# A change to a kernel

A Trainium2 kernel in raw Bass for eight cores. Each change is traced through the code before it is run; then its result is given, and at the end why.

## The inputs

From the reference program:

~~~python
kernel_name = 'mk_seq_preln_d1_jaxref_2048_250bc4'
def setup_inputs(seed: int = 0):
    np.random.seed(seed)
    _w = jnp.asarray
    def _L0_attn_setup():
        import jax, jax.numpy as jnp
        import numpy as np
        N_HEADS = 16
        N_KV_HEADS = 4
        HEAD_DIM = 128
        D_MODEL = 2048
        SINK = 4
        WINDOW = 256
        B, T = (2, 2048)
        def _sink_window_mask(t: int) -> jnp.ndarray:
            pos = jnp.arange(t)
            q = pos[:, None]
            k = pos[None, :]
            return (k <= q) & ((k < SINK) | (k >= q - WINDOW + 1))
        def _masked_softmax(scores: jnp.ndarray, mask: jnp.ndarray) -> jnp.ndarray:
            floor = jnp.finfo(scores.dtype).min
            ms = jnp.where(mask, scores, floor)
            row_max = jnp.max(ms, axis=-1, keepdims=True)
            row_max = jnp.where(jnp.isfinite(row_max), row_max, jnp.zeros_like(row_max))
            ex = jnp.exp(ms - row_max) * mask.astype(scores.dtype)
            denom = jnp.maximum(jnp.sum(ex, axis=-1, keepdims=True), 1e-09)
            return ex / denom
        key = jax.random.key(seed)
        k0, k1, k2, k3, k4 = jax.random.split(key, 5)
        s = 1.0 / np.sqrt(D_MODEL)
        return {'x': jax.random.normal(k0, (B, T, D_MODEL), dtype=jnp.float32), 'wq': jax.random.normal(k1, (N_HEADS * HEAD_DIM, D_MODEL), dtype=jnp.float32) * s, 'wk': jax.random.normal(k2, (N_KV_HEADS * HEAD_DIM, D_MODEL), dtype=jnp.float32) * s, 'wv': jax.random.normal(k3, (N_KV_HEADS * HEAD_DIM, D_MODEL), dtype=jnp.float32) * s, 'wo': jax.random.normal(k4, (D_MODEL, N_HEADS * HEAD_DIM), dtype=jnp.float32) * s}
    _L0_attn_in = _L0_attn_setup()
    def _L0_ffn_setup():
        import jax, jax.numpy as jnp
        import numpy as np
        HIDDEN = 2048
        INTER = 5632
        B, S = (2, 2048)
        def _ternary(key, shape):
            return jax.random.randint(key, shape, -1, 2).astype(jnp.float32)
        key = jax.random.key(seed)
        ks = jax.random.split(key, 7)
        x = jax.random.normal(ks[0], (B, S, HIDDEN), dtype=jnp.float32)
        gate_w = _ternary(ks[1], (INTER, HIDDEN))
        up_w = _ternary(ks[2], (INTER, HIDDEN))
        down_w = _ternary(ks[3], (HIDDEN, INTER))
        gate_s = jax.random.uniform(ks[4], (INTER,), minval=0.01, maxval=0.1, dtype=jnp.float32)
        up_s = jax.random.uniform(ks[5], (INTER,), minval=0.01, maxval=0.1, dtype=jnp.float32)
        down_s = jax.random.uniform(ks[6], (HIDDEN,), minval=0.01, maxval=0.1, dtype=jnp.float32)
        return {'x': x, 'gate_w': gate_w, 'up_w': up_w, 'down_w': down_w, 'gate_s': gate_s, 'up_s': up_s, 'down_s': down_s}
    _L0_ffn_in = _L0_ffn_setup()
    _d = {
        "L0_attn_x": _L0_attn_in["x"],
        "L0_attn_wq": _L0_attn_in["wq"],
        "L0_attn_wk": _L0_attn_in["wk"],
        "L0_attn_wv": _L0_attn_in["wv"],
        "L0_attn_wo": _L0_attn_in["wo"],
        "L0_ffn_gate_w": _L0_ffn_in["gate_w"],
        "L0_ffn_up_w": _L0_ffn_in["up_w"],
        "L0_ffn_down_w": _L0_ffn_in["down_w"],
        "L0_ffn_gate_s": _L0_ffn_in["gate_s"],
        "L0_ffn_up_s": _L0_ffn_in["up_s"],
        "L0_ffn_down_s": _L0_ffn_in["down_s"],
    }
    _x0 = _d["L0_attn_x"]
    _d["L0_attn_x"] = jax.random.normal(jax.random.fold_in(jax.random.key(seed), 1), (4, 4096, 2048), dtype=_x0.dtype)
    del _x0
    return _d
~~~

## The kernel

This version passes the check below. Parts that the changes do not touch are left out, as marked.

~~~python
import contextlib
import math
import ml_dtypes
import numpy as np
import concourse.bass as bass
import concourse.mybir as mybir
from concourse.bass_utils import run_bass_kernel_spmd
F32 = mybir.dt.float32
BF16 = mybir.dt.bfloat16
AF = mybir.ActivationFunctionType
ALU = mybir.AluOpType
AX = mybir.AxisListType
D = 2048
DC = 16
NH = 16
NKV = 4
HD = 128
INTER = 5632
IC = 44
TOK = 2048
NT = 16
HALO = 256
SINK = 4
BUF_T = HALO + TOK + SINK
NBT = 19
BT_PAD = 2320
NQI = 16
SPAN = 1024
NSPAN = 2
# ... lines 30 to 32 left out
EPS = 1e-5
def _make_mask(core):
    h = core % 2
    base = h * TOK
# ... lines 37 to 49 left out
    for qi in range(NQI):
        for j in range(SINK):
            if h == 0 and (128 * qi) <= (HALO + j) < (128 * qi + 384):
                continue
# ... lines 54 to 56 left out
def _prep_lhsT(w, oc):
    return np.ascontiguousarray(w.reshape(oc, 128, DC, 128).transpose(0, 3, 2, 1))
def _prep_wvt(wv):
    return np.ascontiguousarray(
        np.ascontiguousarray(wv.T).reshape(DC, 128, 512).transpose(1, 0, 2))
# ... lines 62 to 67 left out
UNITS = NQI * NKV
def _rows(b):
    return SINK if b == NB - 1 else 128
def build_nc():
    nc = bass.Bass("TRN2", target_bir_lowering=False)
    dxo = nc.dram_tensor("xo", [TOK, D], F32, kind="ExternalInput").ap()
    dxh = nc.dram_tensor("xh", [HALO, D], F32, kind="ExternalInput").ap()
    dxs = nc.dram_tensor("xs", [SINK, D], F32, kind="ExternalInput").ap()
    dmask = nc.dram_tensor("mask", [NQI, 128, SC_N], F32, kind="ExternalInput").ap()
    dwqt = nc.dram_tensor("wqt", [16, 128, DC, 128], F32, kind="ExternalInput").ap()
    dwkt = nc.dram_tensor("wkt", [4, 128, DC, 128], F32, kind="ExternalInput").ap()
    dwvt = nc.dram_tensor("wvt", [128, DC, 512], F32, kind="ExternalInput").ap()
    dwot = nc.dram_tensor("wot", [4, 128, 16, 512], F32, kind="ExternalInput").ap()
    dgt = nc.dram_tensor("gt", [IC, 128, DC, 128], F32, kind="ExternalInput").ap()
    dut = nc.dram_tensor("ut", [IC, 128, DC, 128], F32, kind="ExternalInput").ap()
    ddnt = nc.dram_tensor("dnt", [4, 11, 128, 4, 512], F32, kind="ExternalInput").ap()
    dgs = nc.dram_tensor("gsc", [128, IC], F32, kind="ExternalInput").ap()
    dus = nc.dram_tensor("usc", [128, IC], F32, kind="ExternalInput").ap()
    ddsb = nc.dram_tensor("dsb", [128, D], F32, kind="ExternalInput").ap()
# ... lines 87 to 93 stand in the diff
        assert off + SB_BASE + size <= 229376, (name, off + size)
        return nc.alloc_sbuf_tensor_at(name, shape, dtype,
                                       offset=off + SB_BASE).ap()
    idf = sb("idf", 0, [128, 128], F32)
    stats = sb("stats", 512, [128, 24], F32)
# ... lines 99 to 112 stand in the diff
    xnst = [sb(f"xnst_{i}", 129664 + 8192 * i, [128, D], F32)
            for i in range(2)]
    wkt_sb = sb("wkt_sb", 146048, [128, 4, DC, 128], BF16)
    wvt_sb = sb("wvt_sb", 162432, [128, DC, 512], BF16)
    wqb = [sb(f"wqb_{i}", 178816 + 4096 * i, [128, DC, 128], BF16)
           for i in range(2)]
    wot_sb = [sb(f"wot{g}", off, [128, 16, 512], BF16)
              for g, off in enumerate((178816, 140800, 157184, 195200))]
    exb = [sb(f"ex_{i}", 69696 + 800 * i, [128, 392], BF16)
           for i in range(4)]
    prb = [sb(f"pr_{i}", 198336 + 1568 * i, [128, 392], F32)
           for i in range(4)]
    ptb = [sb(f"pt_{i}", 204608 + 4096 * i, [128, 4, 4, 128], BF16)
           for i in range(2)]
# ... lines 127 to 155 stand in the diff
    def a_src(b):
        if b < 2:
            return dxh[128 * b:128 * b + 128]
        if b < 18:
            return dxo[128 * (b - 2):128 * (b - 2) + 128]
        return dxs
    def kgroup(g):
# ... lines 163 to 179 stand in the diff
    st_neg = [stats[:, 8 + i:9 + i] for i in range(4)]
# ... lines 181 to 190 stand in the diff
    c_ld = sem("c_ld")
    wk_ld, wv_ld = sem("wk_ld"), sem("wv_ld")
    x_ld = [sem(f"x_ld{i}") for i in range(3)]
    sum_done, sq_done, stat_done = sem("sum_done"), sem("sq_done"), sem("stat_done")
    sd_done, rs_done, xn_done = sem("sd_done"), sem("rs_done"), sem("xn_done")
    tp_done, xt_act, xt_dve = sem("tp_done"), sem("xt_act"), sem("xt_dve")
    vp_done, v_done = sem("vp_done"), sem("v_done")
    kp_done, k_done = sem("kp_done"), sem("k_done")
    wq_ld = [sem(f"wq_ld{i}") for i in range(2)]
    qp_done, q_done = sem("qp_done"), sem("q_done")
    wo_ld = [sem(f"wo_ld{i}") for i in range(4)]
    mk_ld = [sem(f"mk_ld{i}") for i in range(2)]
    sc_done, mask_done, max_done = sem("sc_done"), sem("mask_done"), sem("max_done")
# ... lines 204 to 224 stand in the diff
        e.dma_start(out=gs_sb, in_=dgs).then_inc(c_ld, 16)
        e.dma_start(out=us_sb, in_=dus).then_inc(c_ld, 16)
        for b in range(NB):
            if b >= 3:
                e.wait_ge(xn_done, b - 2)
            e.dma_start(out=xbuf[b % 3][0:_rows(b), :],
                        in_=a_src(b)).then_inc(x_ld[b % 3], 16)
        for qi in range(NQI):
            if qi < 2:
                e.wait_ge(qp_done, 64)
# ... lines 235 to 301 stand in the diff
        e.dma_start(out=wvt_sb, in_=dwvt, max_dma_last_dim=8192).then_inc(wv_ld, 16)
        for hc in range(16):
            if hc < 2:
                e.wait_ge(xn_done, 18)
            else:
                e.wait_ge(qp_done, 4 * (hc - 1))
            e.dma_start(out=wqb[hc % 2], in_=dwqt[hc],
                        max_dma_last_dim=8192).then_inc(wq_ld[hc % 2], 16)
        e.wait_ge(qp_done, 64)
        e.dma_start(out=wot_sb[0], in_=dwot[0],
                    max_dma_last_dim=8192).then_inc(wo_ld[0], 16)
        for g in range(1, 4):
            if g == 1:
                e.wait_ge(sc_done, 4 * UNITS)
            if g == 3:
# ... lines 317 to 341 stand in the diff
            if s <= NB + 1:
                b = s - 2
                rw = _rows(b)
                e.wait_ge(xn_done, b + 1)
                for hf in range(4):
                    if b >= 1:
                        e.wait_ge(xt_dve if hf % 2 else xt_act, 2 * (b - 1) + hf // 2 + 1)
                    for c in range(4):
                        o = 128 * (4 * hf + c)
                        ins = e.transpose(out=ph(4 + hf)[:, 128 * c:128 * c + rw],
                                          in_=xnst[b % 2][0:rw, o:o + 128],
                                          identity=idf[0:rw, 0:rw])
                    ins.then_inc(tp_done, 1)
            if s < 3:
                continue
# ... lines 357 to 364 left out
            for dc in range(DC):
                ins = e.matmul(ph(b % 2)[0:rw, :],
                               lhsT=xnT[:, dc, 128 * b:128 * b + rw],
                               rhs=wvt_sb[:, dc, :],
                               start=(dc == 0), stop=(dc == DC - 1))
            ins.then_inc(vp_done, 1)
            if b % 4 == 3 or b == NB - 1:
# ... lines 372 to 375 left out
                for hc in range(4):
                    if 4 * g + hc >= 2:
                        e.wait_ge(k_done, 4 * g + hc - 1)
                    for dc in range(DC):
                        ins = e.matmul(ph(2 + hc % 2)[:, 0:ng],
                                       lhsT=wkt_sb[:, hc, dc, :],
                                       rhs=xnT[:, dc, g0:g0 + ng],
                                       start=(dc == 0), stop=(dc == DC - 1))
                    ins.then_inc(kp_done, 1)
        for hc in range(16):
            e.wait_ge(wq_ld[hc % 2], 16 * (hc // 2 + 1))
            for g in range(4):
# ... lines 388 to 390 left out
                for dc in range(DC):
                    ins = e.matmul(ph(4 + n % 2), lhsT=wqb[hc % 2][:, dc, :],
                                   rhs=xnT[:, dc, HALO + 512 * g:HALO + 512 * g + 512],
                                   start=(dc == 0), stop=(dc == DC - 1))
                ins.then_inc(qp_done, 1)
        def p_transposes(u, j):
            n = 4 * u + j
            e.wait_ge(pr_done, n + 1)
            if n >= 2:
                e.wait_ge(pt_done, 2 * (n - 1))
            for s in range(3):
                e.transpose(out=ph(6 + j % 2)[:, 128 * s:128 * s + 128],
                            in_=prb[j][:, 128 * s:128 * s + 128], identity=idf)
            e.transpose(out=ph(6 + j % 2)[0:4, 384:512], in_=prb[j][:, 384:SC_N],
                        identity=idf).then_inc(ptp_done, 1)
        def p_times_v(u):
            qi, kv = divmod(u, NKV)
            bank = ph(4 + u % 2)
# ... lines 409 to 414 left out
            e.matmul(bank, lhsT=vtm[0:4, 18, kv, :], rhs=ptb[u % 2][0:4, 3, :, :],
                     start=False, stop=True).then_inc(pv_done, 1)
# ... lines 417 to 419 left out
        for u in range(UNITS):
            qi, kv = divmod(u, NKV)
            for j in range(4):
                if u:
                    p_transposes(u - 1, j)
                    e.wait_ge(ex_done, 4 * (u - 1) + j + 1)
                q = qall[:, 4 * kv + j, 128 * qi:128 * qi + 128]
                e.matmul(ph(j)[:, 0:384], lhsT=q, rhs=kfm[:, kv, 128 * qi:128 * qi + 384],
                         start=True, stop=True)
                e.matmul(ph(j)[:, 384:SC_N], lhsT=q, rhs=kfm[:, kv, 2304:2308],
                         start=True, stop=True).then_inc(sc_done, 1)
            if u:
                p_times_v(u - 1)
# ... lines 433 to 513 stand in the diff
            if s < NB:
                e.wait_ge(x_ld[s % 3], 16 * (s // 3 + 1))
                e.reduce_sum(st1(s, 0), xbuf[s % 3][0:_rows(s), :], AX.X,
                             negate=True).then_inc(sum_done, 1)
            if 1 <= s <= NB:
                b = s - 1
                nm, sq, mn, m2, ve, var, sd, rs = (st1(b, i) for i in range(8))
                nb = var
                e.wait_ge(sum_done, b + 1)
                e.tensor_scalar_mul(mn, nm, 1.0 / D).then_inc(stat_done, 1)
                e.wait_ge(sq_done, b + 1)
                e.tensor_scalar(ve, sq, 1.0 / D, EPS, ALU.mult, ALU.add).then_inc(stat_done, 1)
# ... lines 526 to 530 left out
                e.reciprocal(rs, sd).then_inc(rs_done, 1)
# ... lines 532 to 536 left out
                e.tensor_scalar(xnst[b % 2][0:_rows(b), :], xbuf[b % 3][0:_rows(b), :],
                                rs, nb, ALU.mult, ALU.add).then_inc(xn_done, 1)
            if s >= 2:
                b = s - 2
                for hf in (1, 3):
                    e.wait_ge(tp_done, 4 * b + hf + 1)
                    view = ph(4 + hf).rearrange("p (c q) -> p c q", c=4)[:, :, 0:_rows(b)]
                    e.tensor_copy(xnT[:, 4 * hf:4 * hf + 4, 128 * b:128 * b + _rows(b)],
                                  view).then_inc(xt_dve, 1)
        for n in range(64):
            hc, g = divmod(n, 4)
            e.wait_ge(qp_done, n + 1)
            e.tensor_scalar_mul(qall[:, hc, 512 * g:512 * g + 512], ph(4 + n % 2),
                                QSCALE).then_inc(q_done, 1)
        for u in range(UNITS):
            qi = u // NKV
            for j in range(4):
# ... lines 554 to 557 left out
                e.tensor_add(ph(j)[:, 0:SC_N], ph(j)[:, 0:SC_N],
                             mkb[qi % 2]).then_inc(mask_done, 1)
                e.wait_ge(mask_done, n + 1)
                e.reduce_max(st_neg[j], ph(j)[:, 0:SC_N], AX.X,
                             negate=True).then_inc(max_done, 1)
            for j in range(4):
                n = 4 * u + j
                e.wait_ge(ex_done, n + 1)
                e.tensor_scalar_max(st_den[j], st_sum[j], 1e-9).then_inc(nrm_done, 1)
                e.wait_ge(nrm_done, 2 * n + 1)
                e.reciprocal(st_rec[j], st_den[j]).then_inc(nrm_done, 1)
                e.wait_ge(nrm_done, 2 * n + 2)
                if u:
# ... lines 571 to 606 stand in the diff
                    e.wait_ge(silu_done, n + 1)
# ... lines 608 to 636 stand in the diff
            e.wait_ge(vp_done, b + 1)
            e.copy(vtm[0:_rows(b), b, :, :],
                   ph(b % 2)[0:_rows(b), :].rearrange("p (k h) -> p k h", k=NKV)
                   ).then_inc(v_done, 1)
            if b % 4 == 3 or b == NB - 1:
                g0, ng = kgroup(b // 4)
                for hc in range(4):
                    e.wait_ge(kp_done, 4 * (b // 4) + hc + 1)
                    e.copy(kfm[:, hc, g0:g0 + ng],
                           ph(2 + hc % 2)[:, 0:ng]).then_inc(k_done, 1)
        for s in range(NB + 3):
            if s < NB:
# ... lines 649 to 653 left out
                e.activation(ajunk[0:_rows(s), :], xbuf[s % 3][0:_rows(s), :], AF.Square,
                             accum_out=st1(s, 1)).then_inc(sq_done, 1)
            if 1 <= s <= NB:
                b = s - 1
                e.wait_ge(stat_done, 4 * b + 4)
                e.activation(st1(b, 6), st1(b, 5), AF.Sqrt).then_inc(sd_done, 1)
            if 2 <= s <= NB + 1:
                b = s - 2
                for hf in (0, 2):
                    e.wait_ge(tp_done, 4 * b + hf + 1)
                    view = ph(4 + hf).rearrange("p (c q) -> p c q", c=4)[:, :, 0:_rows(b)]
                    e.copy(xnT[:, 4 * hf:4 * hf + 4, 128 * b:128 * b + _rows(b)],
# ... lines 666 to 668 left out
        def pt_out(u, j):
            n = 4 * u + j
            bank = ph(6 + j % 2)
            if u >= 2:
                e.wait_ge(pv_done, u - 1)
            e.wait_ge(ptp_done, n + 1)
            e.copy(ptb[u % 2][:, 0:3, j, :],
                   bank[:, 0:384].rearrange("p (s q) -> p s q", s=3)).then_inc(pt_done, 1)
            e.copy(ptb[u % 2][0:4, 3, j, :], bank[0:4, 384:512]).then_inc(pt_done, 1)
        def ao_out(u):
            qi, kv = divmod(u, NKV)
            e.wait_ge(pv_done, u + 1)
            e.copy(aoall[:, 4 * kv:4 * kv + 4, 128 * qi:128 * qi + 128],
                   ph(4 + u % 2).rearrange("p (j q) -> p j q", j=4)).then_inc(ao_done, 1)
        for u in range(UNITS):
# ... lines 684 to 686 left out
            for j in range(4):
                n = 4 * u + j
                e.wait_ge(max_done, n + 1)
                if u:
                    e.wait_ge(pr_done, n - 3)
                e.activation(exb[j][:, 0:SC_N], ph(j)[:, 0:SC_N], AF.Exp, bias=st_neg[j],
                             accum_out=st_sum[j]).then_inc(ex_done, 1)
            if u:
                ao_out(u - 1)
# ... lines 696 to 770 stand in the diff
        blk.scalar(scalar)
        blk.sync(sync)
        blk.gpsimd(gpsimd)
    stack.close()
    return nc
_NC_CACHE = None
def kernel(L0_attn_x, L0_attn_wq, L0_attn_wk, L0_attn_wv, L0_attn_wo,
# ... lines 778 to 791 left out
    shared = {
# ... lines 793 to 796 left out
        "gt": _prep_lhsT(gw, IC),
        "ut": _prep_lhsT(uw, IC),
        "dnt": _prep_dnt(dw),
        "gsc": np.ascontiguousarray(gs.reshape(IC, 128).T),
        "usc": np.ascontiguousarray(us.reshape(IC, 128).T),
        "dsb": np.ascontiguousarray(np.broadcast_to(ds, (128, D))),
        "ide": np.eye(128, dtype=np.float32),
        "cst": np.ascontiguousarray(np.broadcast_to(
            np.array([1.0 / D, EPS, -1.0, 0.0], np.float32), (128, 4))),
    }
    in_maps = []
    for core in range(8):
        s, h = core // 2, core % 2
        m = dict(shared)
        m["xo"] = np.ascontiguousarray(x[s, h * TOK:(h + 1) * TOK])
        m["xh"] = np.ascontiguousarray(
            x[s, 1792:2048] if h == 1 else x[s, 0:HALO])
        m["xs"] = np.ascontiguousarray(x[s, 0:SINK])
        m["mask"] = _make_mask(core)
        in_maps.append(m)
    if _NC_CACHE is None:
        _NC_CACHE = build_nc()
    res = run_bass_kernel_spmd(_NC_CACHE, in_maps, core_ids=list(range(8)))
    out = np.empty((4, 4096, D), dtype=np.float32)
    for core in range(8):
        s, h = core // 2, core % 2
        out[s, h * TOK:(h + 1) * TOK] = res.results[core]["out"]
    return out
~~~

## The check

Each version is built for the chip and then run in the instruction-level simulator with its race detector on. The run must end, and the outputs must be finite and agree with the reference within bounds. A version can fail by a data race, a semaphore race, a deadlock, NaN or inf, wrong values, a read of memory that it has not written, or a refusal by the build. The simulator fills memory that was never written with NaN and refuses most reads of bytes that still belong to an earlier tile.

## Change 1, to the kernel above

~~~diff
--- before.py
+++ after.py
@@ -87,7 +87,8 @@
     dide = nc.dram_tensor("ide", [128, 128], F32, kind="ExternalInput").ap()
     dcst = nc.dram_tensor("cst", [128, 4], F32, kind="ExternalInput").ap()
     dout = nc.dram_tensor("out", [TOK, D], F32, kind="ExternalOutput").ap()
-    dx1 = nc.dram_tensor("x1spill", [TOK, D], BF16, kind="Internal").ap()
+    dx1 = nc.dram_tensor("x1spill", [TOK, D], F32, kind="Internal").ap()
+    dxn2 = nc.dram_tensor("xn2spill", [8, 128, D], BF16, kind="Internal").ap()
     SB_BASE = 16512
     def sb(name, off, shape, dtype):
         size = int(np.prod(shape[1:])) * (4 if dtype == F32 else 2)
@@ -99,14 +100,14 @@
     gs_sb = sb("gs_sb", 608, [128, IC], F32)
     us_sb = sb("us_sb", 800, [128, IC], F32)
     cst_sb = sb("cst_sb", 992, [128, 4], F32)
-    xnT = sb("xnT", 1024, [128, DC, BT_PAD], BF16)
+    xnT = sb("xnT", 1024, [128, DC, BUF_T], BF16)
+    idb = sb("idb", 74880, [128, 128], BF16)
+    bnst = sb("bnst", 75136, [128, 4, 6], F32)
     aoall = sb("aoall", 1024, [128, NH, TOK], BF16)
-    xbuf2 = [sb(f"xb2_{i}", 66560 + 4096 * i, [128, 1024], F32)
-             for i in range(2)]
     h_a = sb("h_a", 1024, [128, 36, SPAN], BF16)
     kfm = sb("kfm", 75264, [128, NKV, BT_PAD], BF16)
     vtm = sb("vtm", 93824, [128, NBT, NKV, HD], BF16)
-    x1_sb = sb("x1", 75264, [128, NT, D], BF16)
+    x1b = [sb(f"x1_{i}", 75264 + 8192 * i, [128, D], F32) for i in range(3)]
     qall = sb("qall", 113280, [128, NH, TOK], BF16)
     xbuf = [sb(f"xb_{i}", off, [128, D], F32)
             for i, off in enumerate((113280, 121472, 178816))]
@@ -127,29 +128,21 @@
     mkb = [sb(f"mk_{i}", 66560 + 1568 * i, [128, SC_N], F32)
            for i in range(2)]
     h_b = sb("h_b", 140800, [128, 8, SPAN], BF16)
-    xn2T = sb("xn2T", 157184, [128, DC, SPAN], BF16)
-    dsb_sb = sb("dsb_sb", 157184, [128, D], F32)
-    gub = [sb(f"gub_{i}", 189952 + 4096 * i, [128, DC, 128], BF16)
-           for i in range(4)]
-    dnb = [sb(f"dnb_{i}", off, [128, 4, 512], BF16)
-           for i, off in enumerate((189952, 194048, 206336))]
-    dnf = [sb(f"dnf_{i}", off, [128, D], F32)
-           for i, off in enumerate((165376, 177664))]
-    gf = [[sb(f"gf_{s}{j}", 75264 + 32768 * s + 8192 * j, [128, D], F32)
-           for j in range(2)] for s in range(2)]
-    x1r = [[sb(f"x1r_{s}{j}", 75264 + 32768 * s + 4096 * j,
-               [128, 4, 512], BF16) for j in range(2)]
-           for s in range(2)]
-    osb = [sb(f"osb_{i}", 198144 + 4096 * i, [128, 512], F32)
-           for i in range(2)]
-    xnst2 = sb("xnst2", 206336, [128, 1024], F32)
-    lnjunk = sb("lnjunk", 173568, [128, 1024], F32)
+    xn2T = sb("xn2T", 99840, [128, 8, DC, 128], BF16)
+    xn2 = [sb(f"xn2_{i}", 132608 + 4096 * i, [128, D], BF16) for i in range(2)]
+    xn2s = [sb(f"xn2s_{i}", 66560 + 4096 * i, [128, D], BF16) for i in range(2)]
+    wring = [sb(f"wr_{i}", off, [128, D], BF16) for i, off in enumerate(
+        [173568] + [157184 + 4096 * k for k in range(4)] + [178816 + 4096 * k for k in range(4)])]
+    dsb_sb = sb("dsb_sb", 83456, [128, D], F32)
+    silub = [sb(f"silu_{i}", 195200 + 2048 * i, [128, 512], F32) for i in range(2)]
+    x1r = [sb(f"x1r_{i}", 199296 + 2048 * i, [128, 512], F32) for i in range(4)]
+    osb = [sb(f"osb_{i}", 132608 + 2048 * i, [128, 512], F32) for i in range(4)]
     ajunk = sb("ajunk", 187008, [128, D], F32)
-    silub = sb("silub", 210432, [128, 512], F32)
     pbt = [nc.alloc_psum_tensor(f"pb{i}", [128, 1024], F32).ap()
            for i in range(4)]
     def ph(i):
         return pbt[i // 2][:, 512 * (i % 2):512 * (i % 2) + 512]
+    tps = pbt[3].bitcast(BF16)
     nc.const_aps.register(F32, 1.0 / D, cst_sb[:, 0:1])
     nc.const_aps.register(F32, EPS, cst_sb[:, 1:2])
     nc.const_aps.register(F32, -1.0, cst_sb[:, 2:3])
@@ -163,17 +156,25 @@
         return 512 * g, min(512, BUF_T - 512 * g)
     def h_ap(i):
         return h_a[:, i, :] if i < 36 else h_b[:, i - 36, :]
-    def dn_slot(ci):
-        if ci % 2:
-            return 1
-        return 0 if (ci // 2) % 2 == 0 else 2
-    def wait_dn_used(e, sp, ci):
-        if ci % 11 == 10:
-            e.wait_ge(dp_done, 32 * sp + 8 * (ci // 11 + 1))
+    NW = 2 * IC + 44
+    NSLOT = len(wring)
+    def w_source(n):
+        m = n % NW
+        if m >= 2 * IC:
+            ci = m - 2 * IC
+            return ddnt[ci // 11, ci % 11].rearrange("p k h -> p (k h)")
+        return (dut if m % 2 else dgt)[m // 2].rearrange("p c h -> p (c h)")
+    def wait_w_loaded(e, n):
+        e.wait_ge(w_ld[n % NSLOT], 16 * (n // NSLOT + 1))
+    def wait_w_used(e, n):
+        sp, m = divmod(n, NW)
+        if m < 2 * IC:
+            e.wait_ge(up_done if m % 2 else gp_done, 2 * IC * sp + 2 * (m // 2 + 1))
+        elif (m - 2 * IC) % 11 == 10:
+            e.wait_ge(dp_done, 32 * sp + 8 * ((m - 2 * IC) // 11 + 1))
         else:
+            ci = m - 2 * IC
             e.wait_ge(d_used, 40 * sp + ci - ci // 11 + 1)
-    def ln2_slot(sp, ci):
-        return (ci - 4) // 4 if sp == 0 and 4 <= ci < 36 and ci % 4 == 0 else None
     def st1(b, i):
         o = 8 * (b % 2) + i
         return stats[0:_rows(b), o:o + 1]
@@ -181,10 +182,9 @@
     st_sum = [stats[:, 12 + i:13 + i] for i in range(4)]
     st_den = [stats[:, 16 + i:17 + i] for i in range(4)]
     st_rec = [stats[:, 20 + i:21 + i] for i in range(4)]
-    w_nm, w_sq, w_sq2, w_sqt, w_mn, w_m2, w_sd, w_ve = (
-        stats[:, 16 + i:17 + i] for i in range(8))
-    f_rs = [stats[:, 2 * t:2 * t + 1] for t in range(8)]
-    f_nb = [stats[:, 2 * t + 1:2 * t + 2] for t in range(8)]
+    l2_mv = [stats[:, 8 * i:8 * i + 2] for i in range(2)]
+    l2_sd, l2_rs, l2_nb = ([stats[:, 8 * i + k:8 * i + k + 1] for i in range(2)]
+                           for k in (2, 3, 4))
     stack = contextlib.ExitStack()
     def sem(name):
         return stack.enter_context(nc.semaphore(name))
@@ -204,21 +204,20 @@
     ex_done, nrm_done, pr_done = sem("ex_done"), sem("nrm_done"), sem("pr_done")
     ptp_done, pt_done = sem("ptp_done"), sem("pt_done")
     pv_done, ao_done = sem("pv_done"), sem("ao_done")
-    x2_ld = [sem(f"x2_ld{i}") for i in range(2)]
-    op_done, x1_done, spilled = sem("op_done"), sem("x1_done"), sem("spilled")
-    l2_sum, l2_chain, l2_rs, l2_fin = sem("l2_sum"), sem("l2_chain"), sem("l2_rs"), sem("l2_fin")
-    xn2_done, tp2_done, xt2_done = sem("xn2_done"), sem("tp2_done"), sem("xt2_done")
-    g_ld = [sem(f"g_ld{i}") for i in range(2)]
-    g_cast, u_ld = sem("g_cast"), [sem(f"u_ld{i}") for i in range(2)]
+    id_done = sem("id_done")
+    x2_ld = [sem(f"x2_ld{i}") for i in range(3)]
+    op_done, x1_done, x1_st = sem("op_done"), sem("x1_done"), [sem(f"x1_st{i}") for i in range(3)]
+    bn_done, mv_done, sd2_done = sem("bn_done"), sem("mv_done"), sem("sd2_done")
+    rs2_done, nb2_done, xn2_done = sem("rs2_done"), sem("nb2_done"), sem("xn2_done")
+    tp2_done, xt2_done = sem("tp2_done"), sem("xt2_done")
+    xn2_st, xn2_ld = [sem(f"xn2_st{i}") for i in range(2)], sem("xn2_ld")
+    w_ld = [sem(f"w_ld{i}") for i in range(NSLOT)]
     gp_done, up_done = sem("gp_done"), sem("up_done")
     silu_done, h_done = sem("silu_done"), sem("h_done")
-    ds_ld = sem("ds_ld")
-    dc_ld = [sem(f"dc_ld{i}") for i in range(2)]
-    df_ld = [sem(f"df_ld{i}") for i in range(2)]
-    d_cast, d_used = sem("d_cast"), sem("d_used")
-    xr_ld = [sem(f"xr_ld{i}") for i in range(2)]
+    ds_ld, d_used = sem("ds_ld"), sem("d_used")
+    xr_ld = [sem(f"xr_ld{i}") for i in range(4)]
     dp_done, om_done, oa_done = sem("dp_done"), sem("om_done"), sem("oa_done")
-    out_st = [sem(f"out_st{i}") for i in range(2)]
+    out_st = [sem(f"out_st{i}") for i in range(4)]
     def sync(e):
         e.dma_start(out=cst_sb, in_=dcst).then_inc(c_ld, 16)
         e.dma_start(out=idf, in_=dide).then_inc(c_ld, 16)
@@ -235,67 +234,58 @@
             else:
                 e.wait_ge(mask_done, 16 * (qi - 1))
             e.dma_start(out=mkb[qi % 2], in_=dmask[qi]).then_inc(mk_ld[qi % 2], 16)
+        def x1_store(t):
+            e.wait_ge(x1_done, 4 * (t + 1))
+            e.dma_start(out=dx1[128 * t:128 * t + 128, :],
+                        in_=x1b[t % 3]).then_inc(x1_st[t % 3], 16)
+        def xn2_store(t):
+            e.wait_ge(xt2_done, t + 1)
+            e.dma_start(out=dxn2[t - 8], in_=xn2s[t % 2]).then_inc(xn2_st[t % 2], 16)
         for t in range(NT):
-            for half in range(2):
-                if t == 0:
-                    e.wait_ge(pr_done, 4 * UNITS)
-                else:
-                    e.wait_ge(x1_done, 4 * (t - 1) + 2 * half + 2)
-                e.dma_start(out=xbuf2[half],
-                            in_=dxo[128 * t:128 * t + 128,
-                                    1024 * half:1024 * half + 1024]
-                            ).then_inc(x2_ld[half], 16)
-            if t >= 1 and (t - 1) % 8 < 4:
-                e.wait_ge(x1_done, 4 * t)
-                e.dma_start(out=dx1[128 * (t - 1):128 * t, :],
-                            in_=x1_sb[:, t - 1, :]).then_inc(spilled, 16)
+            if t == 0:
+                e.wait_ge(pv_done, UNITS)
+                e.wait_ge(pr_done, 4 * UNITS)
+            if t >= 3:
+                e.wait_ge(xn2_done, t - 2)
+                e.wait_ge(x1_st[t % 3], 16 * (t // 3))
+            e.dma_start(out=x1b[t % 3],
+                        in_=dxo[128 * t:128 * t + 128, :]).then_inc(x2_ld[t % 3], 16)
+            if t >= 1:
+                x1_store(t - 1)
+            if t >= 10:
+                xn2_store(t - 2)
+        x1_store(NT - 1)
+        xn2_store(NT - 2)
+        xn2_store(NT - 1)
+        e.wait_ge(xn2_done, NT)
+        e.wait_ge(x1_st[1], 16 * 5)
+        e.dma_start(out=dsb_sb, in_=ddsb).then_inc(ds_ld, 16)
+        e.wait_ge(x1_st[0], 16 * 6)
+        e.wait_ge(x1_st[2], 16 * 5)
+        def out_tile(n):
+            dmg, t = (n // 8) % 4, 8 * (n // 32) + n % 8
+            return slice(128 * t, 128 * t + 128), slice(512 * dmg, 512 * dmg + 512)
+        def x1_reload(n):
+            rows, cols = out_tile(n)
+            e.dma_start(out=x1r[n % 4], in_=dx1[rows, cols]).then_inc(xr_ld[n % 4], 16)
+        for n in range(4):
+            x1_reload(n)
         for sp in range(NSPAN):
-            for i in range(IC):
-                if i < 2:
-                    e.wait_ge(xn2_done, 16 * (sp + 1))
-                    e.wait_ge(spilled, 64 * NSPAN)
-                else:
-                    e.wait_ge(g_cast, IC * sp + i - 1)
-                e.dma_start(out=gf[sp][i % 2],
-                            in_=dgt[i].rearrange("p c h -> p (c h)")
-                            ).then_inc(g_ld[i % 2], 16)
-            e.wait_ge(up_done, 2 * IC * (sp + 1))
-            e.dma_start(out=dsb_sb, in_=ddsb).then_inc(ds_ld, 16)
-            def dn_load(ci):
-                fsl = (ci // 2) % 2
-                if ci >= 4:
-                    e.wait_ge(d_cast, 22 * sp + ci // 2 - 1)
-                e.dma_start(out=dnf[fsl],
-                            in_=ddnt[ci // 11, ci % 11].rearrange("p k h -> p (k h)")
-                            ).then_inc(df_ld[fsl], 16)
-            def x1_reload(d):
-                if d < 2:
-                    e.wait_ge(g_cast, IC * (sp + 1))
-                else:
-                    e.wait_ge(oa_done, 32 * sp + 8 * (d - 1))
-                for tt in range(4):
-                    e.dma_start(out=x1r[sp][d % 2][:, tt, :],
-                                in_=dx1[128 * (8 * sp + tt):128 * (8 * sp + tt) + 128,
-                                        512 * d:512 * d + 512]
-                                ).then_inc(xr_ld[d % 2], 16)
-            dn_load(1)
-            x1_reload(0)
-            for ci in range(44):
-                dmg, i4 = divmod(ci, 11)
-                if i4 == 5 and dmg < 3:
-                    x1_reload(dmg + 1)
-                if ci + 2 < 44 and ci % 2:
-                    dn_load(ci + 2)
-                if i4 == 10:
-                    for tt in range(8):
-                        n = 32 * sp + 8 * dmg + tt
-                        t = 8 * sp + tt
-                        e.wait_ge(oa_done, n + 1)
-                        e.dma_start(out=dout[128 * t:128 * t + 128,
-                                             512 * dmg:512 * dmg + 512],
-                                    in_=osb[tt % 2]).then_inc(out_st[tt % 2], 16)
-        e.wait_ge(out_st[0], 16 * 32)
-        e.wait_ge(out_st[1], 16 * 32)
+            if sp == 0:
+                e.wait_ge(up_done, 2 * IC)
+                e.wait_ge(xn2_st[0], 16 * 4)
+                e.wait_ge(xn2_st[1], 16 * 4)
+                for tt in range(8):
+                    e.dma_start(out=xn2T[:, tt, :, :].rearrange("p c q -> p (c q)"),
+                                in_=dxn2[tt]).then_inc(xn2_ld, 16)
+            for n in range(32 * sp, 32 * sp + 32):
+                rows, cols = out_tile(n)
+                e.wait_ge(oa_done, n + 1)
+                e.dma_start(out=dout[rows, cols], in_=osb[n % 4]).then_inc(out_st[n % 4], 16)
+                if n + 4 < 64:
+                    x1_reload(n + 4)
+        for k in range(4):
+            e.wait_ge(out_st[k], 16 * 16)
     def gpsimd(e):
         e.dma_start(out=wkt_sb, in_=dwkt.rearrange("h p c i -> p h c i"),
                     max_dma_last_dim=8192).then_inc(wk_ld, 16)
@@ -317,25 +307,13 @@
                 e.wait_ge(pv_done, UNITS)
             e.dma_start(out=wot_sb[g], in_=dwot[g],
                         max_dma_last_dim=8192).then_inc(wo_ld[g], 16)
-        for sp in range(NSPAN):
-            for i in range(IC):
-                if i >= 2:
-                    e.wait_ge(up_done, 2 * IC * sp + 2 * (i - 1))
-                elif sp == 0:
-                    e.wait_ge(op_done, 64)
-                else:
-                    e.wait_ge(out_st[i % 2], 16 * 16)
-                e.dma_start(out=gub[2 + i % 2], in_=dut[i],
-                            max_dma_last_dim=8192).then_inc(u_ld[i % 2], 16)
-            for ci in range(0, 44, 2):
-                if ci == 0:
-                    e.wait_ge(gp_done, 2 * IC * (sp + 1))
-                elif ci == 2:
-                    e.wait_ge(tp2_done, 32 * (sp + 1))
-                else:
-                    wait_dn_used(e, sp, ci - 4)
-                e.dma_start(out=dnb[dn_slot(ci)], in_=ddnt[ci // 11, ci % 11],
-                            max_dma_last_dim=8192).then_inc(dc_ld[(ci // 2) % 2], 16)
+        for n in range(NSPAN * NW):
+            if n == 1:
+                e.wait_ge(op_done, 64)
+            if n >= NSLOT:
+                wait_w_used(e, n - NSLOT)
+            e.dma_start(out=wring[n % NSLOT], in_=w_source(n),
+                        max_dma_last_dim=8192).then_inc(w_ld[n % NSLOT], 16)
     def tensor(e):
         e.wait_ge(c_ld, 64)
         for s in range(2, NB + 3):
@@ -433,81 +411,91 @@
         for j in range(4):
             p_transposes(UNITS - 1, j)
         p_times_v(UNITS - 1)
+        def xn2_transposes(t):
+            e.wait_ge(xn2_done, t + 1)
+            if t:
+                e.wait_ge(xt2_done, t)
+            for c in range(DC):
+                ins = e.transpose(out=tps[:, 128 * c:128 * c + 128],
+                                  in_=xn2[t % 2][:, 128 * c:128 * c + 128], identity=idb)
+            ins.then_inc(tp2_done, 1)
         e.wait_ge(ex_done, 4 * UNITS)
         e.wait_ge(ao_done, UNITS)
+        e.wait_ge(id_done, 1)
         for t in range(NT):
             for g in range(4):
+                n = 4 * t + g
                 if t == 0:
                     e.wait_ge(wo_ld[g], 16)
-                if t >= 2:
-                    e.wait_ge(x1_done, 4 * (t - 2) + g + 1)
+                if n >= 6:
+                    e.wait_ge(x1_done, n - 5)
                 for hh in range(NH):
-                    ins = e.matmul(ph(4 * (t % 2) + g),
-                                   lhsT=aoall[:, hh, 128 * t:128 * t + 128],
+                    ins = e.matmul(ph(n % 6), lhsT=aoall[:, hh, 128 * t:128 * t + 128],
                                    rhs=wot_sb[g][:, hh, :],
                                    start=(hh == 0), stop=(hh == NH - 1))
                 ins.then_inc(op_done, 1)
+                if g == 2 and t:
+                    xn2_transposes(t - 1)
         for sp in range(NSPAN):
-            if sp == 0:
-                e.wait_ge(x1_done, 4 * NT)
-            else:
-                e.wait_ge(om_done, 32)
-            for n in range(16 * sp, 16 * sp + 16):
-                e.wait_ge(xn2_done, n + 1)
-                for sub in range(2):
-                    if n - 16 * sp >= 2:
-                        e.wait_ge(xt2_done, 2 * (n - 2) + sub + 1)
-                    for c in range(4):
-                        o = 128 * (4 * sub + c)
-                        ins = e.transpose(out=ph(4 + 2 * (n % 2) + sub)[:, 128 * c:128 * c + 128],
-                                          in_=xnst2[:, o:o + 128], identity=idf)
-                    ins.then_inc(tp2_done, 1)
             for i in range(IC):
                 gu = 2 * IC * sp + 2 * i
-                for grp in range(2):
+                w = NW * sp + 2 * i
+                def gate(grp):
                     if grp == 0:
-                        e.wait_ge(g_cast, IC * sp + i + 1)
-                    if i == 0:
-                        e.wait_ge(xt2_done, 32 * sp + 16 * (grp + 1))
-                    if i == 1:
-                        e.wait_ge(xt2_done, 32 * (sp + 1))
+                        wait_w_loaded(e, w)
                     if i >= 2:
                         e.wait_ge(silu_done, gu - 4 + grp + 1)
-                    cols = slice(512 * grp, 512 * grp + 512)
+                    elif sp:
+                        e.wait_ge(om_done, 28 if i == 0 else 32)
+                    elif i == 0:
+                        e.wait_ge(x1_done, 4 * NT)
+                        e.wait_ge(xt2_done, 4 * (grp + 1))
                     for dc in range(DC):
-                        ins = e.matmul(ph(4 * (i % 2) + grp), lhsT=gub[i % 2][:, dc, :],
-                                       rhs=xn2T[:, dc, cols],
+                        ins = e.matmul(ph(4 * (i % 2) + grp),
+                                       lhsT=wring[w % NSLOT][:, 128 * dc:128 * dc + 128],
+                                       rhs=xn2T[:, 4 * grp:4 * grp + 4, dc, :],
                                        start=(dc == 0), stop=(dc == DC - 1))
                     ins.then_inc(gp_done, 1)
+                def up(grp):
                     if grp == 0:
-                        e.wait_ge(u_ld[i % 2], 16 * (22 * sp + i // 2 + 1))
+                        wait_w_loaded(e, w + 1)
                     if i >= 2:
                         e.wait_ge(h_done, gu - 4 + grp + 1)
                     for dc in range(DC):
-                        ins = e.matmul(ph(4 * (i % 2) + 2 + grp), lhsT=gub[2 + i % 2][:, dc, :],
-                                       rhs=xn2T[:, dc, cols],
+                        ins = e.matmul(ph(4 * (i % 2) + 2 + grp),
+                                       lhsT=wring[(w + 1) % NSLOT][:, 128 * dc:128 * dc + 128],
+                                       rhs=xn2T[:, 4 * grp:4 * grp + 4, dc, :],
                                        start=(dc == 0), stop=(dc == DC - 1))
                     ins.then_inc(up_done, 1)
+                if sp and i == 0:
+                    e.wait_ge(xn2_ld, 16 * 8)
+                if sp == 0 and i == 1:
+                    e.wait_ge(xt2_done, NT)
+                gate(0)
+                gate(1)
+                if sp == 0 and i == 0:
+                    xn2_transposes(NT - 1)
+                up(0)
+                up(1)
             e.wait_ge(silu_done, 2 * IC * (sp + 1))
-            e.wait_ge(h_done, 2 * IC * (sp + 1))
             for ci in range(44):
                 dmg, i4 = divmod(ci, 11)
-                if ci % 2:
-                    e.wait_ge(d_cast, 22 * sp + ci // 2 + 1)
-                else:
-                    e.wait_ge(dc_ld[(ci // 2) % 2], 16 * (11 * sp + ci // 4 + 1))
-                for k in range(4):
-                    i = 4 * i4 + k
-                    for tt in range(8):
-                        if i == 0 and dmg:
-                            e.wait_ge(om_done, 32 * sp + 8 * (dmg - 1) + tt + 1)
+                w = NW * sp + 2 * IC + ci
+                wait_w_loaded(e, w)
+                if i4 == 10 or ci == 0:
+                    e.wait_ge(h_done, 2 * IC * (sp + 1))
+                for tt in range(8):
+                    if i4 == 0 and dmg:
+                        e.wait_ge(om_done, 32 * sp + 8 * (dmg - 1) + tt + 1)
+                    for k in range(4):
+                        i = 4 * i4 + k
                         ins = e.matmul(ph(tt), lhsT=h_ap(i)[:, 128 * tt:128 * tt + 128],
-                                       rhs=dnb[dn_slot(ci)][:, k, :],
+                                       rhs=wring[w % NSLOT][:, 512 * k:512 * k + 512],
                                        start=(i == 0), stop=(i == IC - 1))
-                        if i == IC - 1:
-                            ins.then_inc(dp_done, 1)
-                        elif k == 3 and tt == 7:
-                            ins.then_inc(d_used, 1)
+                    if i4 == 10:
+                        ins.then_inc(dp_done, 1)
+                    elif tt == 7:
+                        ins.then_inc(d_used, 1)
     def vector(e):
         e.wait_ge(c_ld, 64)
         for s in range(NB + 2):
@@ -571,36 +559,23 @@
                     e.wait_ge(ptp_done, n - 3)
                 e.tensor_scalar_mul(prb[j][:, 0:SC_N], exb[j][:, 0:SC_N],
                                     st_rec[j]).then_inc(pr_done, 1)
-        def ln2_sum(t):
-            e.wait_ge(x1_done, 4 * (t + 1))
-            if t:
-                e.wait_ge(l2_fin, t)
-            e.reduce_sum(w_nm, x1_sb[:, t, :], AX.X, negate=True).then_inc(l2_sum, 1)
-        def ln2_rs(t):
-            e.wait_ge(l2_chain, 8 * (t + 1))
-            e.reciprocal(f_rs[t % 8], w_sd).then_inc(l2_rs, 1)
         for t in range(NT):
+            e.wait_ge(x2_ld[t % 3], 16 * (t // 3 + 1))
             for g in range(4):
-                e.wait_ge(op_done, 4 * t + g + 1)
-                if g % 2 == 0:
-                    e.wait_ge(x2_ld[g // 2], 16 * (t + 1))
-                e.tensor_add(x1_sb[:, t, 512 * g:512 * g + 512], ph(4 * (t % 2) + g),
-                             xbuf2[g // 2][:, 512 * (g % 2):512 * (g % 2) + 512]
-                             ).then_inc(x1_done, 1)
-            if t < 8:
-                ln2_sum(t)
-                ln2_rs(t)
+                n = 4 * t + g
+                xs = x1b[t % 3][:, 512 * g:512 * g + 512]
+                e.wait_ge(op_done, n + 1)
+                e.tensor_add(xs, ph(n % 6), xs).then_inc(x1_done, 1)
+                e.wait_ge(x1_done, n + 1)
+                e.bn_stats(bnst[:, g, :], xs).then_inc(bn_done, 1)
+            e.wait_ge(bn_done, 4 * (t + 1))
+            e.bn_aggr(l2_mv[t % 2], bnst.rearrange("p g s -> p (g s)")).then_inc(mv_done, 1)
+            e.wait_ge(sd2_done, t + 1)
+            e.reciprocal(l2_rs[t % 2], l2_sd[t % 2]).then_inc(rs2_done, 1)
+            e.wait_ge(rs2_done, t + 1)
+            e.tensor_scalar(l2_nb[t % 2], l2_mv[t % 2][:, 0:1], l2_rs[t % 2], -1.0,
+                            ALU.mult, ALU.mult).then_inc(nb2_done, 1)
         for sp in range(NSPAN):
-            for n in range(16 * sp, 16 * sp + 16):
-                tt, hh = divmod(n - 16 * sp, 2)
-                for sub in range(2):
-                    dc0 = 8 * hh + 4 * sub
-                    e.wait_ge(tp2_done, 2 * n + sub + 1)
-                    if n == 16 and sub == 0:
-                        e.wait_ge(d_cast, 22)
-                    e.tensor_copy(xn2T[:, dc0:dc0 + 4, 128 * tt:128 * tt + 128],
-                                  ph(4 + 2 * hh + sub).rearrange("p (c q) -> p c q", c=4)
-                                  ).then_inc(xt2_done, 1)
             for i in range(IC):
                 for grp in range(2):
                     n = 2 * IC * sp + 2 * i + grp
@@ -608,29 +583,23 @@
                     e.wait_ge(up_done, n + 1)
                     e.scalar_tensor_tensor(h_ap(i)[:, 512 * grp:512 * grp + 512],
                                            ph(4 * (i % 2) + 2 + grp), us_sb[:, i:i + 1],
-                                           silub, ALU.mult, ALU.mult).then_inc(h_done, 1)
-            e.wait_ge(ds_ld, 16 * (sp + 1))
-            for ci in range(44):
-                dmg, i4 = divmod(ci, 11)
-                if (tt := ln2_slot(sp, ci)) is not None:
-                    ln2_sum(8 + tt)
-                    ln2_rs(8 + tt)
-                if i4 < 10:
-                    continue
-                for tt in range(8):
-                    n = 32 * sp + 8 * dmg + tt
-                    t = 8 * sp + tt
-                    e.wait_ge(dp_done, n + 1)
-                    if n >= 2:
-                        e.wait_ge(out_st[tt % 2], 16 * (n // 2))
-                    e.tensor_mul(osb[tt % 2], ph(tt),
-                                 dsb_sb[:, 512 * dmg:512 * dmg + 512]).then_inc(om_done, 1)
-                    e.wait_ge(om_done, n + 1)
-                    if tt == 0:
-                        e.wait_ge(xr_ld[dmg % 2], 64 * (2 * sp + dmg // 2 + 1))
-                    xsrc = (x1r[sp][dmg % 2][:, tt, :] if tt < 4 else
-                            x1_sb[:, t, 512 * dmg:512 * dmg + 512])
-                    e.tensor_add(osb[tt % 2], osb[tt % 2], xsrc).then_inc(oa_done, 1)
+                                           silub[n % 2], ALU.mult, ALU.mult).then_inc(h_done, 1)
+            e.wait_ge(ds_ld, 16)
+            def add_residual(n):
+                e.wait_ge(xr_ld[n % 4], 16 * (n // 4 + 1))
+                e.wait_ge(om_done, n + 1)
+                e.tensor_add(osb[n % 4], osb[n % 4], x1r[n % 4]).then_inc(oa_done, 1)
+            for n in range(32 * sp, 32 * sp + 32):
+                dmg = (n // 8) % 4
+                e.wait_ge(dp_done, n + 1)
+                if n >= 4:
+                    e.wait_ge(out_st[n % 4], 16 * (n // 4))
+                e.tensor_mul(osb[n % 4], ph(n % 8),
+                             dsb_sb[:, 512 * dmg:512 * dmg + 512]).then_inc(om_done, 1)
+                if n % 8:
+                    add_residual(n - 1)
+                if n % 8 == 7:
+                    add_residual(n)
     def scalar(e):
         e.wait_ge(c_ld, 64)
         def project_out(b):
@@ -696,75 +665,40 @@
         for j in range(4):
             pt_out(UNITS - 1, j)
         ao_out(UNITS - 1)
-        def ln2_stats(t):
-            c0 = 8 * t
-            e.wait_ge(x1_done, 4 * (t + 1))
+        def xn2_apply(t):
+            e.wait_ge(mv_done, t + 1)
+            e.activation(l2_sd[t % 2], l2_mv[t % 2][:, 1:2], AF.Sqrt,
+                         bias=EPS).then_inc(sd2_done, 1)
+            e.wait_ge(nb2_done, t + 1)
+            if t >= 2:
+                e.wait_ge(tp2_done, t - 1)
+            e.activation(xn2[t % 2], x1b[t % 3], AF.Identity, bias=l2_nb[t % 2],
+                         scale=l2_rs[t % 2]).then_inc(xn2_done, 1)
+        def xn2_out(t):
+            e.wait_ge(tp2_done, t + 1)
+            if t < 8:
+                dst = xn2T[:, t, :, :].rearrange("p c q -> p (c q)")
+            else:
+                dst = xn2s[t % 2]
+                if t >= 10:
+                    e.wait_ge(xn2_st[t % 2], 16 * ((t - 8) // 2))
+            e.copy(dst, tps).then_inc(xt2_done, 1)
+        e.copy(idb, idf).then_inc(id_done, 1)
+        for t in range(NT):
+            xn2_apply(t)
             if t:
-                e.wait_ge(l2_fin, t)
-            e.activation(lnjunk, x1_sb[:, t, 0:1024], AF.Square,
-                         accum_out=w_sq).then_inc(l2_chain, 1)
-            e.wait_ge(l2_chain, c0 + 1)
-            e.activation(lnjunk, x1_sb[:, t, 1024:2048], AF.Square,
-                         accum_out=w_sq2).then_inc(l2_chain, 1)
-            e.wait_ge(l2_sum, t + 1)
-            e.activation(w_mn, w_nm, AF.Identity, scale=1.0 / D).then_inc(l2_chain, 1)
-            e.wait_ge(l2_chain, c0 + 2)
-            e.activation(w_sqt, w_sq, AF.Identity, bias=w_sq2).then_inc(l2_chain, 1)
-            e.wait_ge(l2_chain, c0 + 3)
-            e.activation(w_m2, w_mn, AF.Square).then_inc(l2_chain, 1)
-            e.wait_ge(l2_chain, c0 + 4)
-            e.activation(w_ve, w_sqt, AF.Identity, scale=1.0 / D, bias=EPS).then_inc(l2_chain, 1)
-            e.wait_ge(l2_chain, c0 + 6)
-            e.activation(w_sq, w_m2, AF.Identity, scale=-1.0, bias=w_ve).then_inc(l2_chain, 1)
-            e.wait_ge(l2_chain, c0 + 7)
-            e.activation(w_sd, w_sq, AF.Sqrt).then_inc(l2_chain, 1)
-            e.wait_ge(l2_rs, t + 1)
-            e.activation(f_nb[t % 8], w_mn, AF.Identity,
-                         scale=f_rs[t % 8]).then_inc(l2_fin, 1)
-        for t in range(8):
-            ln2_stats(t)
+                xn2_out(t - 1)
         for sp in range(NSPAN):
-            if sp == 0:
-                e.wait_ge(op_done, 64)
-            else:
-                e.wait_ge(dp_done, 32)
-            for n in range(16 * sp, 16 * sp + 16):
-                tt, hh = divmod(n - 16 * sp, 2)
-                e.wait_ge(l2_fin, 8 * sp + tt + 1)
-                if n:
-                    e.wait_ge(tp2_done, 2 * n)
-                e.activation(xnst2, x1_sb[:, 8 * sp + tt, 1024 * hh:1024 * hh + 1024],
-                             AF.Identity, bias=f_nb[tt], scale=f_rs[tt]).then_inc(xn2_done, 1)
-            def gate_cast(i):
-                e.wait_ge(g_ld[i % 2], 16 * (22 * sp + i // 2 + 1))
-                if i >= 2:
-                    e.wait_ge(gp_done, 2 * IC * sp + 2 * (i - 1))
-                e.copy(gub[i % 2].rearrange("p c h -> p (c h)"),
-                       gf[sp][i % 2]).then_inc(g_cast, 1)
-            gate_cast(0)
             for i in range(IC):
-                if i + 1 < IC:
-                    gate_cast(i + 1)
                 for grp in range(2):
                     n = 2 * IC * sp + 2 * i + grp
+                    if n == 2:
+                        xn2_out(NT - 1)
                     e.wait_ge(gp_done, n + 1)
-                    if n:
-                        e.wait_ge(h_done, n)
-                    e.activation(silub, ph(4 * (i % 2) + grp), AF.Silu,
+                    if n >= 2:
+                        e.wait_ge(h_done, n - 1)
+                    e.activation(silub[n % 2], ph(4 * (i % 2) + grp), AF.Silu,
                                  scale=gs_sb[:, i:i + 1]).then_inc(silu_done, 1)
-            def down_cast(ci):
-                e.wait_ge(df_ld[(ci // 2) % 2], 16 * (11 * sp + ci // 4 + 1))
-                if ci >= 3:
-                    wait_dn_used(e, sp, ci - 2)
-                elif ci == 1:
-                    e.wait_ge(gp_done, 2 * IC * (sp + 1))
-                e.copy(dnb[1].rearrange("p k h -> p (k h)"),
-                       dnf[(ci // 2) % 2]).then_inc(d_cast, 1)
-            for ci in range(44):
-                if ci + 1 < 44 and (ci + 1) % 2:
-                    down_cast(ci + 1)
-                if (tt := ln2_slot(sp, ci)) is not None:
-                    ln2_stats(8 + tt)
     with nc.Block() as blk:
         blk.tensor(tensor)
         blk.vector(vector)
~~~

### Trace

1. Hunks in order.
- `dx1` becomes F32 and `dxn2` is new DRAM.
- `xnT` shrinks to 2308 columns; `idb`, `bnst`, `x1b[3]`, `xn2T`, `xn2[2]`, `xn2s[2]`, a nine-slot `wring`, `silub[2]`, `x1r[4]`, `osb[4]` and a moved `dsb_sb` replace the old buffers.
- `tps` is a bf16 view of banks 6 and 7.
- `w_source`, `wait_w_loaded` and `wait_w_used` index one weight stream of 2 x 132 loads.
- Stats columns are renamed and semaphores replaced.
- sync: x1 loads, spills, `dxn2` stores and reload, residual reloads, output stores.
- gpsimd: the ring loads.
- tensor: transposes inside the output projection, then gate/up and down.
- vector: bn_stats, h, residual.
- scalar: apply, transpose evacuation, silu.

2. SBUF intervals. `xnT` is 16*2308*2 = 73856 bytes, 1024..74880. `idb` is 74880..75136 and `bnst` 75136..75232, below `kfm` at 75264. The largest xnT column is 2307 (`min(512, BUF_T - 512 * g)`), so the shrink is harmless. `x1b` is 75264..99840, `xn2T` 99840..132608, `xn2` 132608..140800 with `osb` on the same bytes, `h_b` 140800..157184. `wring` takes 173568..177664, 157184..173568 and 178816..195200. `silub` is 195200..199296 and `x1r` 199296..207488. `h_a` is 1024 + 36*2048, so 1024..74752. `xn2s` is 66560..74752, exactly rows 32 to 35 of `h_a`. That overlap needs an order; step 9 takes it.

3. Are old readers gone before the new writers? `x1b` lies over kfm and vtm; sync waits `pv_done, UNITS`, which is after every score and P·V matmul. Ring slot 0 lies on qall; gpsimd has already waited `pv_done, UNITS` for wot 3. Slots 1 to 8 lie on wot 2 and wot 0; `if n == 1: e.wait_ge(op_done, 64)` covers them. `x1r` lies on wot 3, prb and ptb; sync has waited `xn2_done, NT`, which follows op_done 64 through vector. `dsb_sb` at 83456 is `x1b[1]`: waits on xn2_done 16 and `x1_st[1]` 80 (t = 1, 4, 7, 10, 13) cover its readers.

4. x1 and statistics. At t=3 the load into `x1b[0]` waits xn2_done 1 and x1_st[0] 16. At t=15 it waits xn2_done 13 and x1_st[0] 80. Vector adds in place, waits `x1_done, n + 1`, then bn_stats; bn_aggr waits bn_done 4(t+1). Scalar Sqrt waits mv_done; reciprocal waits sd2_done; nb waits rs2_done; the apply waits nb2_done. With t parity, bn_aggr(t) overwrites mv after vector waited sd2_done for t-2. `l2_rs` is overwritten after sd2_done t+1, which ScalarE's strict FIFO queue places after apply t-2. No open hole.

5. Output projection PSUM. Group n uses bank n%6 and waits `x1_done, n - 5`, releasing group n-6. Transposes use banks 6 and 7; their old readers, ptb copies, precede ao_done 64. `tps`, `xn2` and `idb` are all bf16, which matches the skill's PSUM statement that a transpose writes the input dtype; `id_done` guards idb. Transpose t waits xt2_done t, so the single tps is free.

6. Could the four queues block each other? PE at t=1, g=2 waits xn2_done 1, needing op_done 4, already issued. Scalar runs apply(t), then out(t-1). At t=10 sync issues load 10, x1_store(9), xn2_store(8); the last waits xt2_done 9, which scalar gives after apply(9). Scalar out(10), in trip 11, waits xn2_st[0] 16, from store 8. At the end PE issues gate(0), gate(1), then transpose 15; scalar does silu 0 and 1, then out(15), and PE's i=1 waits xt2_done 16. All move forward.

7. Gate/up, ring and down. Load n waits use of n-9. For m < 88, counts are 88*sp + 2*(m//2+1). For down, ci=9 needs d_used 10; ci=11 needs 11-1+1 = 11; ci=10 needs dp_done 8. Forty d_used increments per span agree. Span 1 gate banks 0, 1 and up banks 2, 3 need om_done 28; i=1 needs 32. `silub[n%2]` waits h_done n-1. `xn2T` is reloaded after up_done 88, and PE waits xn2_ld 128.

8. Output. `osb[n%4]` waits out_st 16*(n//4); add n follows mul n by `om_done, n + 1`; `x1r[n%4]` is reloaded only after oa_done n+1. DRAM `dx1` reloads follow x1_st 96, 80 and 80. `dxn2` reads follow xn2_st 64 and 64. Each out_st ends at 256. These close.

9. Now the xn2s overlap. The last stores are `e.dma_start(out=dxn2[t - 8], in_=xn2s[t % 2]).then_inc(xn2_st[t % 2], 16)` for t=14 (66560..70656) and t=15 (70656..74752). They read SBUF until xn2_st reaches 64 on each semaphore. In span 0, vector at i=32 writes `h_ap(32)`, 66560..68608, and at i=34 writes 70656..72704. What does it wait for? The visible waits are up_done 65 and silu_done 65.

Could either carry the stores' completion? up_done comes from PE, whose waits are w_ld, silu_done, h_done, xt2_done and tp2-related ones. xt2_done 16 proves scalar wrote xn2s, not that a DMA read it. Scalar's only xn2_st wait is `16 * ((t - 8) // 2)`: at t=14 and 15 it is 48, covering stores 8 to 13 only. gpsimd waits gp_done, up_done and dp_done, never xn2_st.

The only wait for 64 is in sync, `e.wait_ge(xn2_st[0], 16 * 4)`, placed after `e.wait_ge(up_done, 2 * IC)`. up_done 88 comes when all span 0 up matmuls are done, so that wait cannot precede h row 32. Vector itself first waits on anything sync issued later at `ds_ld`, after all 44 h rows. The skill's DMA page says completion is not FIFO per issuing engine.

So reads by stores 14 and 15 and the vector writes of h rows 32 to 35 have no order. In time they sit about thirty gate/up trips apart, so values would likely survive; a detector based on ordering edges would still report them.

10. Ranking. No deadlock, space or uninitialised read was found. The one fault is the unordered write over `xn2s[0]` while store 14 is not known to be complete, then the same for `xn2s[1]`. It exists as a missing edge on every schedule, though the overlap in time is improbable. The forecast is a data race at h row 32 of span 0; the remaining doubt is whether the detector judges by edges or by observed overlap.

Verdict before the run: it fails with a data race (chance of passing: 27 in 100).

### Result

The version failed with a data race.

~~~text
RaceCondition: Single-core race (core 0)
WRITE(h_a_52) without proper synchronization with prior op READ(xn2s_0_88) that updates xn2_st0 to 64, but this WRITE only waited on xn2_st0 >= 48. The prior op is SDMA packets on HWDGE queue of SP (qSPDynamicHW) engines 0,1,2,3,4,5,6,7,8,9,10,11,12,13,14,15 (#77 on engine 0).
Prior Instruction I-23103 :  SP DMACopy out=[dt.bfloat16@xn2spill_set+1572864:[[2048, 128], [1, 2048]]] in=[dt.bfloat16@xn2s_0_88_set:[[2048, 128], [1, 2048]]] queue=qSPDynamicHW mode=Copy oob_is_err=True cce_op=AluOpType.bypass single_packet=False ant_dge_precooked=True  update:S[xn2_st0]+=16
Current Instruction I-19406 : DVE TensorScalarPtr out=[dt.bfloat16@h_a_52_set+32768:[[36864, 128], [1, 512]]] in=[dt.float32@pb1_set:[[1024, 128], [1, 512]], dt.float32@us_sb_46_set+32:[[44, 128], [1, 1]], dt.float32@silu_0_100_set:[[512, 128], [1, 512]]] op0=AluOpType.mult reverse0=False op1=AluOpType.mult reverse1=False apply_transpose=False is_tensor_scalar_addr=False is_scalar_tensor_tensor=True is_tensor_tensor_scan=False negate_second_output=False  update:S[h_done]++1
~~~

## Trying a fix

Step 9 found it. `h_a_52` is row 32, TensorScalarPtr is vector's `scalar_tensor_tensor`, and `xn2s_0_88` is read by store 14, which takes `xn2_st0` to 64; 48 is scalar's inherited wait. Row 34 meets store 15 likewise. Vector needs 64 on each semaphore before those rows.

~~~diff
--- before.py
+++ after.py
@@ -581,4 +581,6 @@
                     n = 2 * IC * sp + 2 * i + grp
                     e.wait_ge(silu_done, n + 1)
+                    if sp == 0 and grp == 0 and i in (32, 34):
+                        e.wait_ge(xn2_st[(i - 32) // 2], 16 * 4)
                     e.wait_ge(up_done, n + 1)
                     e.scalar_tensor_tensor(h_ap(i)[:, 512 * grp:512 * grp + 512],
~~~

Each xn2_st receives four stores, so 64 means both the last read and all before it are complete. Rows 32 and 33 lie over `xn2s[0]`, rows 34 and 35 over `xn2s[1]`; vector's order carries the waits to the second row and to span 1. Sync issues both stores before its wait for up_done 88, so no cycle forms. No space or increment changes. The remaining risk is a hidden fault in the down projection or span 1, whose counts recount cleanly. Chance of passing: 87 in 100.

The patched version passed the check.

The run confirms that with the two waits the reported pair is gone and that nothing else in the check fails; the patched version was not run on a chip. The patch cures the fault: each wait stands before the first row on the half it guards. It gives up only the freedom to write rows 32 to 35 before stores 14 and 15 complete. No run tested the row 34 wait alone, so its need rests on the code.

## Why change 1 failed

The rule, from the DMA page of the Trainium skill, is that only the full completion count shows that a DMA has finished. Before the change these bytes held `xbuf2`, and vector itself waited for the full `x2_ld` count of each load before its add, so its later h writes were ordered after those loads.

On a chip the order is equally missing, and a late store would spill h values in place of xn2. About thirty gate/up trips separate the two, so damage is improbable (not run).

The trace in hindsight. The forecast was right, and by the true cause. Step 9 decided it, with the inherited count of 48 and the missing 64. Its lists of waits are inexact: PE waits on no `tp2_done`, its list leaves out, among others, `x1_done` and `xn2_done`, and gpsimd's leaves out `op_done` and `d_used`. None of these carries an `xn2_st` count above 48 to row 32 of span 0.

The message settles step 10's open doubt, "whether the detector judges by edges or by observed overlap": it reports a wait count that is too low, although about thirty trips lie between the two accesses. The second pair that step 9 named, store 15 against rows 34 and 35, does not appear in the message. The patched version does not have it, because vector waits for 64 on `xn2_st[1]` before row 34. No step rested on left-out lines.

To carry over. When a new DMA staging buffer shares SBUF bytes with a later compute output, check that the engine writing that output is ordered after the full completion count of the buffer's last stores. The reuse wait inside the staging loop covers only the stores before them.
